# A change to a kernel

A Trainium2 kernel in raw Bass. Each change is traced through the code before it is run; then its result is given, and at the end why.

## The inputs

From the reference program:

~~~python
kernel_name = 'mk_gnn_resnorm_d1_gnn_r8_c74cbb'
_drawn_inputs = setup_inputs
def setup_inputs(seed: int=0):
    np.random.seed(seed)
    _w = jnp.asarray
    def _rec_inputs():
        import jax
        import jax.numpy as jnp
        _gk = jax.random.key(seed)
        x = -0.0003713 + 1 * jax.random.normal(jax.random.fold_in(_gk, 1), (6250, 256), jnp.float32)
        src = jax.random.randint(jax.random.fold_in(_gk, 2), (100000,), 0, 6250, jnp.int32)
        dst = jnp.minimum((6250 * jax.random.uniform(jax.random.fold_in(_gk, 3), (100000,)) ** 2.0).astype(jnp.int32), 49999)
        _o = jnp.argsort(dst, stable=True)
        src = src[_o]
        dst = dst[_o]
        edge_attr_64 = 0.000189758 + 1.00013 * jax.random.normal(jax.random.fold_in(_gk, 12), (100000, 64), jnp.float32)
        return (x, src, dst, edge_attr_64)
    x, src, dst, edge_attr_64 = _rec_inputs()
    def _L0_gnn_setup():
        import jax, jax.numpy as jnp
        import numpy as np
        N_NODES = 6250
        N_EDGES = 100000
        NODE_IN = 256
        EDGE_OUT = 64
        GLOBAL_IN = 128
        NODE_OUT = 256
        HIDDEN = 512
        N_GRAPHS = 64
        key = jax.random.key(seed)
        ks = jax.random.split(key, 8)
        x = jax.random.normal(ks[0], (N_NODES, NODE_IN), dtype=jnp.float32)
        edge_index = jax.random.randint(ks[1], (2, N_EDGES), 0, N_NODES, dtype=jnp.int64)
        edge_attr = jax.random.normal(ks[2], (N_EDGES, EDGE_OUT), dtype=jnp.float32)
        u = jax.random.normal(ks[3], (N_GRAPHS, GLOBAL_IN), dtype=jnp.float32)
        batch = jnp.sort(jax.random.randint(ks[4], (N_NODES,), 0, N_GRAPHS, dtype=jnp.int64))
        in_dim = NODE_IN + EDGE_OUT + GLOBAL_IN
        b1s = 1.0 / np.sqrt(in_dim)
        b2s = 1.0 / np.sqrt(HIDDEN)
        W1 = jax.random.uniform(ks[5], (in_dim, HIDDEN), dtype=jnp.float32, minval=-b1s, maxval=b1s)
        b1 = jnp.zeros((HIDDEN,), dtype=jnp.float32)
        W2 = jax.random.uniform(ks[6], (HIDDEN, NODE_OUT), dtype=jnp.float32, minval=-b2s, maxval=b2s)
        b2 = jnp.zeros((NODE_OUT,), dtype=jnp.float32)
        return {'x': x, 'edge_index': edge_index, 'edge_attr': edge_attr, 'u': u, 'batch': batch, 'W1': W1, 'b1': b1, 'W2': W2, 'b2': b2}
    _L0_gnn_all = _L0_gnn_setup()
    _L0_gnn_in = {k: v for k, v in _L0_gnn_all.items() if k in ('u', 'W1', 'b1', 'W2', 'b2')}
    del _L0_gnn_all
    return {'x': x, 'src': src, 'dst': dst, 'edge_attr_64': edge_attr_64, 'L0_gnn_u': _L0_gnn_in['u'], 'L0_gnn_W1': _L0_gnn_in['W1'], 'L0_gnn_b1': _L0_gnn_in['b1'], 'L0_gnn_W2': _L0_gnn_in['W2'], 'L0_gnn_b2': _L0_gnn_in['b2']}
def setup_inputs(seed=0):
    import zlib
    import numpy as np
    out = dict(_drawn_inputs(seed))
    spreads = {'L0_gnn_b1': (0.0, 0.1), 'L0_gnn_b2': (0.0, 0.1)}
    factors = {}
    for name, (base, spread) in spreads.items():
        noise = np.random.default_rng([zlib.crc32(name.encode()), seed]).standard_normal(out[name].shape)
        drawn = base * np.exp(spread * noise) if base else spread * noise
        out[name] = jnp.asarray(drawn.astype(out[name].dtype))
    for name, factor in factors.items():
        out[name] = (out[name] * factor).astype(out[name].dtype)
    return out
~~~

## The kernel

This version passes the check below. Parts that the changes do not touch are left out, as marked.

~~~python
from contextlib import ExitStack
import concourse.bass as bass
from concourse import mybir
F32 = mybir.dt.float32
BF16 = mybir.dt.bfloat16
I16 = mybir.dt.int16
I32 = mybir.dt.int32
U32 = mybir.dt.uint32
ALU = mybir.AluOpType
ACT = mybir.ActivationFunctionType
AX = mybir.AxisListType
P = 128
NODES, DIM = 6250, 256
EDGES, FEAT = 100000, 64
HID = 512
EPS = 1e-5
ROW = FEAT + 1
TILES = 5
UNITS = 4
FULL_COLS = EDGES // P
PART_ROWS = EDGES - FULL_COLS * P
PASS_TURNS = 17
TURNS = 2 * PASS_TURNS
GROUPS = [(0, 3), (3, 2)]
DIRECT = sum(count for _, count in GROUPS)
DIRECT_AT = [(0,), (1, 2), (3,), (4,)]
DIRECT_COLS = PASS_TURNS * DIRECT
POOL_COLS = FULL_COLS - DIRECT_COLS
N_END = TURNS * UNITS
END_COLS = POOL_COLS - N_END * TILES
END_UNITS = [TILES, TILES, TILES, END_COLS + 1 - 3 * TILES]
assert 0 < END_UNITS[3] <= TILES and len(END_UNITS) == UNITS and PART_ROWS > 0
ALL_UNITS = N_END + len(END_UNITS)
END_TILES = sum(END_UNITS[2:])
SRC_COLS = FULL_COLS + 1
FINAL_ORDER = [*range(END_UNITS[3], TILES), *range(END_UNITS[3])]
EARLY = 3
LATE_PIECES = [(0, 3), (3, 2)]
LATE_FROM = UNITS - 1
FIRST_TABLES = [[(s * TILES + j) % EARLY if s < LATE_FROM else j for j in range(TILES)] for s in range(UNITS)]
ZERO_DMAS = [int(j < EARLY) for j in range(TILES)]
BEFORE = [ZERO_DMAS[j] + sum(tiles.count(j) for tiles in FIRST_TABLES) - UNITS for j in range(TILES)]
SUM_TABLE = TILES - 1
HALVES = [(0, 13), (13, 12), (25, 13), (38, 12)]
OH_COLS = 13
BANK_COLS = 512 // ROW
DUP = 256.0
NP = 125
COLS = NODES // NP
TABLE_ROWS = P * COLS
XPART = 112
KX = DIM // P
KH = HID // P
PASS_COLS = COLS // 2
DENSE_TURNS = COLS // 2
PLAIN_TURNS = TURNS - DENSE_TURNS
X_PIECES = 8
X_PIECE = COLS * DIM // X_PIECES
assert X_PIECES <= PLAIN_TURNS
CHUNKS = 5
CC = COLS // CHUNKS
CHUNK_STEPS = CC // 2
STEPS = COLS // 2
PAIR = 2 * CHUNK_STEPS
PAIRS = STEPS // PAIR
CHUNK_ROW = CC * ROW
NW = 2 * NP
SAME_SLOTS = 2
SUM_SLOTS = 1
OUT_SLOTS = 4
def build(nc, x, src, attr, u, w1, b1, w2, b2, out):
    tables = [nc.dram_tensor(f"table{j}", [TABLE_ROWS, ROW], F32, kind="Internal").ap()
# ... lines 73 to 76 left out
    out_v = out.rearrange("(p c) d -> p (c d)", p=NP)
    table_v = [t.rearrange("(p c) r -> p (c r)", p=P) for t in tables]
    ctx = ExitStack()
    with ctx:
        def sb(name, shape, dt=F32):
            return ctx.enter_context(nc.sbuf_tensor(name, shape, dt))
        def pb(name, shape, dt=F32):
            return ctx.enter_context(nc.psum_tensor(name, shape, dt))
        def sem(name):
            return ctx.enter_context(nc.semaphore(name))
        ident = sb("ident", [P, P])
        same_weight = sb("same_weight", [P, P])
        spare_row = sb("spare_row", [P, 1])
        spare_i = sb("spare_i", [P, 1], I32)
        w1x = sb("w1x", [P, KX, HID])
        w1e = sb("w1e", [FEAT, HID])
        w2s = sb("w2s", [P, KH, DIM])
        b2_all = sb("b2_all", [P, DIM])
        b1_col = sb("b1_col", [P, KH])
        u_col = sb("u_col", [P, 1])
        hid_bias = sb("hid_bias", [P, KH])
        xs = sb("xs", [P, COLS * DIM])
        pre = sb("pre", [P, COLS * HID // P * NP])
        xt = sb("xt", [P, KX, NP])
        partial = sb("partial", [P, TILES * CHUNK_ROW])
        rcount = sb("rcount", [P, CC])
        stats = sb("stats", [P, 2, 2, 6])
        mv = sb("mv", [P, 2, 2, 2])
        std = sb("std", [P, 2, 2])
        rstd = sb("rstd", [P, 2, 2])
        shift = sb("shift", [P, 2, 2])
        eps_col = sb("eps_col", [P, 1])
        srcf = sb("srcf", [P, SRC_COLS])
        src_parts = w2s[:, :, :].rearrange("p k n -> p (k n)")[:, 0:POOL_COLS + 1].bitcast(BF16).rearrange(
            "p (s c) -> p s c", s=2)
        parts_unit = [sb(f"parts_unit{s}", [P, 2, TILES], BF16) for s in range(UNITS)]
        src_unit = [sb(f"src_unit{s}", [P, TILES]) for s in range(UNITS)]
        t_dup = sb("t_dup", [P, TILES])
        idx = [sb(f"idx{s}", [P, TILES], U32) for s in range(UNITS)]
        HALF = 2 * TILES
        PART_LEN = 3 * FEAT + 2
        A_PARTS = 2 * HALF * FEAT
        A_SAME = A_PARTS + HALF * PART_LEN
        A_PAY = A_SAME + TILES * P
        A_ZERO = A_PAY + UNITS * TILES * ROW
        A_IDENT = A_ZERO + P // 2
        A_END = max(A_IDENT + P // 2, 2 * (KH * NW + 2 * DIM + NW) + CHUNK_ROW)
        area = sb("area", [P, A_END])
        attr_raw = [area[:, a * HALF * FEAT:(a + 1) * HALF * FEAT].rearrange("p (t f) -> p t f", f=FEAT) for a in range(2)]
        attr_parts = [area[:, A_PARTS + a * HALF * PART_LEN // 2:A_PARTS + (a + 1) * HALF * PART_LEN // 2]
                      .bitcast(BF16).rearrange("p (t f) -> p t f", f=PART_LEN) for a in range(2)]
        same = [area[:, A_SAME + b * TILES * P // 2:A_SAME + (b + 1) * TILES * P // 2].bitcast(BF16)
                .rearrange("p (t e) -> p t e", e=P) for b in range(2)]
        payload = [area[:, A_PAY + s * TILES * ROW:A_PAY + (s + 1) * TILES * ROW].rearrange("p (t r) -> p t r", r=ROW)
                   for s in range(UNITS)]
        zeros = area[:, A_ZERO:A_IDENT].bitcast(BF16)
        ident_b = area[:, A_IDENT:A_IDENT + P // 2].bitcast(BF16)
        at = 0
        node_area = []
        for length in (KH * NW, 2 * DIM, NW, CHUNK_ROW // 2):
            node_area.append([area[:, at + b * length:at + (b + 1) * length] for b in range(2)])
            at += 2 * length
        h_s, z, aggt, _ = node_area
        acc = [sb("acc0", [P, CHUNK_ROW])[:, :], area[:, at - CHUNK_ROW:at]]
        assert at <= A_END
        x_stage = [w2s[:, :, :].rearrange("p k n -> p (k n)")[:, KH * DIM - DIM:],
                   acc[0][:, DIRECT * FEAT:DIRECT * FEAT + DIM]]
        assert POOL_COLS + 1 <= KH * DIM - DIM and DIRECT * FEAT + DIM <= CHUNK_ROW
        src_i = pre[:, 0:SRC_COLS].bitcast(I32)
        w1u = pre[:, 1024:1024 + HID]
        raw = [acc[0][:, q * FEAT:(q + count) * FEAT].rearrange("p (t f) -> p t f", f=FEAT) for q, count in GROUPS]
        parts = [sb(f"parts{g}", [P, count, PART_LEN], BF16) for g, (_, count) in enumerate(GROUPS)]
        node_of = sb("node_of", [P, OH_COLS * P], I16)
        src_direct = sb("src_direct", [P, len(HALVES), DIRECT_COLS])
        direct_sum = partial[:, 0:PASS_COLS * ROW]
        onehot = [partial[:, at:at + cols * P // 2].bitcast(BF16)
                  for at, cols in ((PASS_COLS * ROW, HALVES[0][1]),
                                   (PASS_COLS * ROW + HALVES[0][1] * P // 2, HALVES[1][1]))]
        assert PASS_COLS * (ROW + P // 2) <= TILES * CHUNK_ROW
        ps = pb("ps", [P, 8 * 512])
        rows_p = ps[:, 0:TILES * P]
        sums_p = ps[:, 2 * 512:2 * 512 + TILES * ROW]
        bias_p = ps[:, 3 * 512:3 * 512 + KH]
# ... lines 160 to 163 left out
        h_p = [ps[:, 2 * b * 512:(2 * b + 2) * 512] for b in range(2)]
        y_p = [ps[:, (4 + b) * 512:(5 + b) * 512] for b in range(2)]
        aggt_p = [ps[0:FEAT, (6 + b) * 512:(6 + b) * 512 + NW] for b in range(2)]
# ... lines 167 to 191 left out
        s_w2 = sem("s_w2")
# ... lines 193 to 195 left out
        s_staged = sem("s_staged")
# ... lines 197 to 200 left out
        s_idx = sem("s_idx")
# ... lines 202 to 204 left out
        s_xb = sem("s_xb")
        s_xt_p = sem("s_xt_p")
# ... lines 207 to 209 left out
        s_own = sem("s_own")
        s_own_dve = sem("s_own_dve")
        s_own_pe = sem("s_own_pe")
        s_part0 = [sem(f"s_part0_{j}") for j in range(TILES)]
        s_acc0 = sem("s_acc0")
        s_part = sem("s_part")
        s_acc = sem("s_acc")
        s_rc = sem("s_rc")
        s_agg = sem("s_agg")
        s_aggt_p = sem("s_aggt_p")
        s_aggt = sem("s_aggt")
        s_h_p = sem("s_h_p")
        s_hsum = sem("s_hsum")
        s_h = sem("s_h")
        s_y = sem("s_y")
        s_z = sem("s_z")
        s_stats = sem("s_stats")
        s_mv = sem("s_mv")
# ... lines 228 to 235 left out
        def _(sp):
# ... lines 237 to 245 left out
            def load_raw(i, g, first):
                q, count = GROUPS[g]
                sp.wait_ge(s_lo, i * 2 + (g + 1))
                sp.dma_start(raw[g].rearrange("p t f -> p (t f)"),
                             attr_main[:, bass.ds(first * FEAT + (POOL_COLS + q) * FEAT, count * FEAT)]
                             ).then_inc(s_raw[g], 16)
# ... lines 252 to 271 left out
            load_attr(3, 1)
            sp.dma_start(w1x[:, :, :], w1[0:DIM, :].rearrange("(k p) n -> p k n", p=P)).then_inc(s_w, 16)
            sp.dma_start(w1u, w1[DIM + FEAT:DIM + FEAT + P, :]).then_inc(s_w, 16)
            with nc.allow_non_contiguous_dma(reason="a vector down the partitions"):
                sp.dma_start(u_col[:, :], u[0, :].rearrange("(p o) -> p o", o=1)).then_inc(s_w, 16)
                sp.dma_start(b1_col[:, :], b1.rearrange("(k p) -> p k", p=P)).then_inc(s_w, 16)
            sp.dma_start(b2_all[:, :], b2.partition_broadcast(P)).then_inc(s_w, 16)
            sp.dma_start(w1e[:, :], w1[DIM:DIM + FEAT, :]).then_inc(s_w2, 16)
            def turn(i, first):
                if first is not None:
                    load_raw(i + 1, 0, first)
                sp.wait_ge(s_attr_lo, i * 2 + 1)
                load_attr(i * 2 + 2, 0)
                if first is not None:
                    load_raw(i + 1, 1, first)
                    sp.wait_ge(s_attr_lo, i * 2 + 2)
                    load_attr(i * 2 + 3, 1)
# ... lines 289 to 304 left out
            tail = attr_raw[1].rearrange("p t f -> p (t f)")
            sp.dma_start(tail[:, 0:full], attr_main[:, at:at + full]).then_inc(s_tail, 16)
            sp.dma_start(tail[0:PART_ROWS, full:full + FEAT], attr[FULL_COLS * P:EDGES, :]).then_inc(s_tail, 16)
            sp.wait_ge(s_staged, 2 * ALL_UNITS)
            sp.wait_ge(s_xt_p, COLS + 2)
            sp.wait_ge(s_xb, COLS + 2)
            sp.dma_start(w2s[:, :, :], w2.rearrange("(k p) n -> p k n", p=P)).then_inc(s_w2, 16)
            for j in FINAL_ORDER:
                uses = BEFORE[j] + N_END + sum(j < tiles for tiles in END_UNITS) + (2 if j == SUM_TABLE else 0)
                sp.wait_ge(s_table[j], 16 * uses)
                sp.dma_start(partial[:, j * CHUNK_ROW:(j + 1) * CHUNK_ROW],
                             table_v[j][:, 0:CHUNK_ROW]).then_inc(s_part0[j], 16)
            def store_step(g, b):
                sp.wait_ge(s_out, g * 2 + 2)
                for lo, hi in ((0, XPART), (XPART, NP)):
                    sp.dma_start(out_v[lo:hi, bass.ds(g * (2 * DIM), 2 * DIM)],
                                 z[b][lo:hi, :]).then_inc(s_store, 16)
                sp.wait_ge(s_store, g * 32 + 32)
                sp.sem_inc(s_stored, 1)
            sp.sem_inc(s_stored, 2)
            with sp.Fori(0, PAIRS) as m:
                for s in range(PAIR):
                    store_step(m * PAIR + s, s % 2)
            for g in range(PAIRS * PAIR, STEPS):
                store_step(g, g % 2)
        @block.gpsimd
        def _(pool):
            nc.gpsimd.iota(src_i[:, POOL_COLS:POOL_COLS + 1], pattern=[[0, 1]], base=NODES,
                           channel_multiplier=1)
            nc.gpsimd.iota(spare_i[:, :], pattern=[[0, 1]], base=NODES, channel_multiplier=1).then_inc(s_fill, 1)
            pool.sem_inc(s_sent, OUT_SLOTS - 1)
            nc.gpsimd.iota(node_of[:, :].rearrange("p (c n) -> p c n", n=P), pattern=[[1, OH_COLS], [COLS, P]], base=0,
                           channel_multiplier=0).then_inc(s_const, 1)
            nc.gpsimd.memset(eps_col[:, :], EPS).then_inc(s_const, 1)
            nc.gpsimd.memset(ident[:, :], 0.0).then_inc(s_const, 1)
            nc.gpsimd.memset(same_weight[:, :], 1.0).then_inc(s_const, 1)
# ... lines 341 to 356 left out
            def scatter_unit(n, s, passes, tiles=TILES):
                pool.wait_ge(s_idx, n + (1 + OUT_SLOTS))
                for j in range(tiles):
                    extra = passes if j == SUM_TABLE else 0
                    pool.wait_ge(s_table[j], n * 16 + 16 * (BEFORE[j] + extra))
                    scatter(s, j, j, j == tiles - 1)
# ... lines 363 to 376 left out
            def add_pass(h, units):
                pool.wait_ge(s_pass_out, (h + 1) * len(direct_p))
                pool.wait_ge(s_table[SUM_TABLE], 16 * (BEFORE[SUM_TABLE] + units + h))
                at = h * PASS_COLS * ROW
                pool.dma_start(table_v[SUM_TABLE][:, at:at + PASS_COLS * ROW], direct_sum,
                               accum_op=ALU.add).then_inc(s_table[SUM_TABLE], 16)
            scatter_turns(1, PASS_TURNS, 0)
            add_pass(0, PASS_TURNS * UNITS)
            scatter_turns(PASS_TURNS, 2 * PASS_TURNS, 1)
            add_pass(1, TURNS * UNITS)
            for s, tiles in enumerate(END_UNITS):
                scatter_unit(N_END + s, s, 2, tiles)
            def add_tables(k, b):
                pool.wait_ge(s_aggt_p, k * CHUNK_STEPS + CHUNK_STEPS)
                for j in range(1, TILES):
                    if j > 1:
                        pool.wait_ge(s_acc, (k - 1) * (TILES - 1) + (j - 1))
                    nc.gpsimd.tensor_tensor(acc[b], partial[:, 0:CHUNK_ROW] if j == 1 else acc[b],
                                            partial[:, j * CHUNK_ROW:(j + 1) * CHUNK_ROW],
                                            ALU.add).then_inc(s_acc, 1)
            def load_chunk(k):
                if k > 1:
                    pool.wait_ge(s_acc, (k - 1) * (TILES - 1))
                for j in range(TILES):
                    pool.dma_start(partial[:, j * CHUNK_ROW:(j + 1) * CHUNK_ROW],
                                   table_v[j][:, bass.ds(k * CHUNK_ROW, CHUNK_ROW)]).then_inc(s_part, 16)
            pool.wait_ge(s_acc0, TILES - 1)
            for k in range(1, CHUNKS):
                load_chunk(k)
                pool.wait_ge(s_part, k * (16 * TILES))
                add_tables(k, k % 2)
        @block.scalar
        def _(act):
            act.sem_inc(s_pay, SUM_SLOTS)
            act.sem_inc(s_xt, 1)
            act.wait_ge(s_srcf, 4)
            def stage(n, s, tiles=TILES):
                act.wait_ge(s_idx, n + 1)
                first = n * TILES
                nc.scalar.copy(src_unit[s][:, 0:tiles], srcf[:, bass.ds(first, tiles)]).then_inc(s_staged, 1)
                nc.scalar.copy(parts_unit[s][:, :, 0:tiles], src_parts[:, :, bass.ds(first, tiles)]).then_inc(s_staged, 1)
            def evacuate(n, s, tiles=TILES):
                act.wait_ge(s_sent, n + 1)
                act.wait_ge(s_sums, n + (1 + SAME_SLOTS))
                nc.scalar.copy(payload[s][:, 0:tiles, :], sums_p[:, 0:tiles * ROW].rearrange("p (t r) -> p t r", r=ROW)
                               ).then_inc(s_pay, 1)
# ... lines 423 to 430 left out
            def attr_high(k, a, loaded, tiles=HALF, first=False):
                if tiles == HALF:
                    act.wait_ge(s_attr[a], loaded * 16)
                else:
                    act.wait_ge(s_tail, 2 * 16)
                if not first:
                    act.wait_ge(s_sums, k * 2)
                nc.scalar.copy(attr_parts[a][:, 0:tiles, 0:FEAT], attr_raw[a][:, 0:tiles, :]).then_inc(s_attr_hi, 1)
            def attr_middle(k, a, tiles=HALF):
                act.wait_ge(s_attr_rest, k + 1)
                nc.scalar.copy(attr_parts[a][:, 0:tiles, FEAT + 2:2 * FEAT + 2],
                               attr_raw[a][:, 0:tiles, :]).then_inc(s_attr_mid, 1)
# ... lines 443 to 505 left out
                    attr_high(2 * TURNS + 1, 1, TURNS + 1, END_TILES)
                    attr_middle(2 * TURNS + 1, 1, END_TILES)
                evacuate(N_END + s, s, tiles)
            act.sem_inc(s_aggt, 2)
            def save_aggt(g, b):
                act.wait_ge(s_aggt_p, g + (1 + PAIR))
                act.wait_ge(s_h_p, g + 1)
                nc.scalar.copy(aggt[b][0:FEAT, :], aggt_p[b]).then_inc(s_aggt, 1)
            def relu(g, b):
                act.wait_ge(s_hsum, g * 2 + (2 + 4))
                nc.scalar.activation(h_s[b], h_s[b], ACT.Relu).then_inc(s_h, 1)
            def normalize(g, b):
                act.wait_ge(s_mv, g * 2 + 2)
                nc.scalar.activation(std[0:NP, b, :], mv[0:NP, b, :, 1], ACT.Sqrt,
                                     bias=eps_col[0:NP, :]).then_inc(s_std, 1)
                act.wait_ge(s_shift, g + 1)
                for c in range(2):
                    nc.scalar.activation(z[b][0:NP, c * DIM:(c + 1) * DIM], z[b][0:NP, c * DIM:(c + 1) * DIM],
                                         ACT.Identity, scale=rstd[0:NP, b, c:c + 1],
                                         bias=shift[0:NP, b, c:c + 1]).then_inc(s_out, 1)
            def step(g, b, left=STEPS):
                if left > 2:
                    save_aggt(g + 2, b)
                if left > 1:
                    relu(g + 1, 1 - b)
                normalize(g, b)
# ... lines 532 to 540 left out
        def _(pe):
# ... lines 542 to 640 left out
            for s, tiles in enumerate(END_UNITS):
                add_up(N_END + s, s, 2 * TURNS + s // 2, tiles)
                if s + 1 < len(END_UNITS):
                    spread(N_END + s + 1, s + 1, END_UNITS[s + 1])
            pe.wait_ge(s_pay, ALL_UNITS + SUM_SLOTS)
            pe.wait_ge(s_pre, COLS + 1)
            pe.wait_ge(s_pass_out, 2 * len(direct_p))
            pe.wait_ge(s_w2, 2 * 16)
            pe.sem_inc(s_h_p, 2)
            pe.sem_inc(s_y, 2)
            def transpose_means(g, b, s):
                pe.wait_ge(s_aggt, g + 1)
                pe.sem_inc(s_own_pe, 1)
                means = acc[s // CHUNK_STEPS % 2].rearrange("p (c r) -> p c r", r=ROW)
                for c in range(2):
                    last = nc.tensor.transpose(aggt_p[b][:, c * NP:(c + 1) * NP],
                                               means[0:NP, s % CHUNK_STEPS * 2 + c, 0:FEAT], ident[0:NP, 0:NP])
                last.then_inc(s_aggt_p, 1)
            def first_layer_edges(g, b):
                pe.wait_ge(s_aggt, g + 3)
                pe.wait_ge(s_hsum, g * 2 + 2)
                for k in range(KH):
                    at = k // 2 * 512 + k % 2 * NW
                    last = nc.tensor.matmul(h_p[b][:, at:at + NW], w1e[:, k * P:(k + 1) * P],
                                            aggt[b][0:FEAT, :], start=True, stop=True)
                last.then_inc(s_h_p, 1)
            def second_layer(g, b):
                pe.wait_ge(s_h, g + 1)
                pe.wait_ge(s_z, g * 2 + 2)
                for c in range(2):
                    for k in range(KH):
                        at = k * NW + c * NP
                        last = nc.tensor.matmul(y_p[b][0:NP, c * DIM:(c + 1) * DIM], h_s[b][:, at:at + NP],
                                                w2s[:, k, :], start=(k == 0), stop=(k == KH - 1))
                last.then_inc(s_y, 1)
            def step(m, s, left=STEPS):
                g = m * PAIR + s
                b = s % 2
                if left > 2:
                    ahead = s + 2
                    if ahead % CHUNK_STEPS == 0:
                        pe.wait_ge(s_agg, m * 2 + (ahead // CHUNK_STEPS + 1))
                    transpose_means(g + 2, b, ahead)
                if left > 1:
                    first_layer_edges(g + 1, 1 - b)
                second_layer(g, b)
# ... lines 687 to 696 left out
        def _(dve):
# ... lines 698 to 729 left out
            def choose_rows(n, s, tiles=TILES):
                dve.wait_ge(s_pay, n + (1 + SUM_SLOTS))
                nc.vector.tensor_scalar(t_dup[:, 0:tiles].unsqueeze(2), payload[s][:, 0:tiles, FEAT:ROW], DUP,
                                        spare_row[:, 0:1], ALU.is_ge, ALU.mult).then_inc(s_dup, 1)
                dve.wait_ge(s_dup, n + 1)
                nc.vector.tensor_tensor(idx[s][:, 0:tiles], t_dup[:, 0:tiles], src_unit[s][:, 0:tiles],
                                        ALU.max).then_inc(s_idx, 1)
# ... lines 737 to 740 left out
            def save_pre(d):
                dve.wait_ge(s_pre_p, d + 2)
                nc.vector.tensor_tensor(pre[:, bass.ds(d * (KH * NP), KH * NP)].rearrange("p (k n) -> p k n", n=NP),
                                        pre_p.rearrange("p (k n) -> p k n", n=NP),
                                        hid_bias[:, :].unsqueeze(2).to_broadcast([P, KH, NP]),
                                        ALU.add).then_inc(s_pre, 1)
            def attr_rest(k, a, tiles=HALF):
                dve.wait_ge(s_attr_hi, k + 1)
                nc.vector.tensor_tensor(attr_raw[a][:, 0:tiles, :], attr_raw[a][:, 0:tiles, :],
                                        attr_parts[a][:, 0:tiles, 0:FEAT], ALU.subtract).then_inc(s_attr_rest, 1)
            def attr_low(k, a, tiles=HALF):
                dve.wait_ge(s_attr_mid, k + 1)
                nc.vector.tensor_tensor(attr_parts[a][:, 0:tiles, 2 * FEAT + 2:PART_LEN], attr_raw[a][:, 0:tiles, :],
                                        attr_parts[a][:, 0:tiles, FEAT + 2:2 * FEAT + 2],
                                        ALU.subtract).then_inc(s_attr_lo, 1)
            def rest(i, g):
                dve.wait_ge(s_hi, i * 2 + (g + 1))
                nc.vector.tensor_tensor(raw[g], raw[g], parts[g][:, :, 0:FEAT], ALU.subtract).then_inc(s_rest, 1)
# ... lines 759 to 762 left out
            def find_nodes(i, q, first, h0):
                for h in range(2):
                    n = HALVES[h0 + h][1] * P
                    dve.wait_ge(s_used, i * (2 * DIRECT) + (2 * q + h + 2 * DIRECT - 1))
                    nc.vector.tensor_scalar(onehot[h][:, 0:n], node_of[:, 0:n],
                                            src_direct[:, h0 + h, bass.ds(first + q, 1)], None,
                                            ALU.is_equal).then_inc(s_onehot, 1)
            def turn(i, d, first, h0=0, last=False):
                n = i * UNITS
                for s in range(UNITS):
                    weigh(n + s, s)
                    find_nodes(i, DIRECT_AT[s][0], first, h0)
                    choose_rows(n + s, s)
                    k, a = i * 2 + (s // 2 + 1), 1 - s // 2
                    m, g = (i, 1) if s < 2 else (i + 1, 0)
                    (attr_low if s % 2 else attr_rest)(k, a)
# ... lines 779 to 783 left out
                        find_nodes(i, q, first, h0)
                    if d is not None and s % 2 == 1:
                        save_pre(d + s // 2)
            attr_rest(0, 0)
            rest(0, 0)
            attr_low(0, 0)
            low_part(0, 0)
# ... lines 791 to 793 left out
            dve.wait_ge(s_bias_p, 1)
            nc.vector.tensor_tensor(hid_bias[:, :], bias_p, b1_col[:, :], ALU.add).then_inc(s_bias, 1)
            dve.wait_ge(s_bias, 1)
            with dve.Fori(PLAIN_TURNS, PASS_TURNS) as i:
# ... lines 798 to 801 left out
            dve.wait_ge(s_attr_lo, 2 * TURNS)
            nc.vector.memset(attr_raw[1][:, END_TILES - 1, :], 0.0).then_inc(s_tail0, 1)
            for s, tiles in enumerate(END_UNITS):
                weigh(N_END + s, s, tiles)
# ... lines 806 to 808 left out
                choose_rows(N_END + s, s, tiles)
            dve.sem_inc(s_hsum, 4)
            dve.sem_inc(s_z, 4)
            def part(j):
                return partial[:, j * CHUNK_ROW:(j + 1) * CHUNK_ROW]
            def chunk_means(k, b):
                rows = acc[b].rearrange("p (c r) -> p c r", r=ROW)
                nc.vector.tensor_scalar(rcount[:, :].unsqueeze(2), rows[:, :, FEAT:ROW], 1.0, None,
                                        ALU.max).then_inc(s_rc, 1)
                dve.wait_ge(s_rc, k * 2 + 1)
                nc.vector.reciprocal(rcount[:, :], rcount[:, :]).then_inc(s_rc, 1)
                dve.wait_ge(s_rc, k * 2 + 2)
                nc.vector.tensor_tensor(rows[:, :, 0:FEAT], rows[:, :, 0:FEAT],
                                        rcount[:, :].unsqueeze(2).to_broadcast([P, CC, FEAT]),
                                        ALU.mult).then_inc(s_agg, 1)
            def hidden_sum(g, b):
                dve.wait_ge(s_h_p, g + 3)
                dve.wait_ge(s_y, g + 1)
                both = pre[:, bass.ds(g * (2 * KH * NP), 2 * KH * NP)].rearrange("p (c k n) -> p k c n", c=2, n=NP)
                for r in range(2):
                    nc.vector.tensor_tensor(
                        h_s[b][:, r * 2 * NW:(r + 1) * 2 * NW].rearrange("p (k c n) -> p k c n", k=2, c=2),
                        h_p[b][:, r * 512:r * 512 + 2 * NW].rearrange("p (k c n) -> p k c n", k=2, c=2),
                        both[:, 2 * r:2 * r + 2, :, :], ALU.add).then_inc(s_hsum, 1)
            def layer_norm(g, b):
                dve.wait_ge(s_y, g + 3)
                dve.wait_ge(s_stored, g + 1)
                for c in range(2):
                    nc.vector.tensor_tensor(z[b][0:NP, c * DIM:(c + 1) * DIM], y_p[b][0:NP, c * DIM:(c + 1) * DIM],
                                            xs[0:NP, bass.ds(g * (2 * DIM) + c * DIM, DIM)],
                                            ALU.add).then_inc(s_z, 1)
                dve.wait_ge(s_z, g * 2 + (2 + 4))
                for c in range(2):
                    nc.vector.bn_stats(stats[0:NP, b, c, :], z[b][0:NP, c * DIM:(c + 1) * DIM]).then_inc(s_stats, 1)
                dve.wait_ge(s_stats, g * 2 + 2)
                dve.sem_inc(s_own_dve, 1)
                for c in range(2):
                    nc.vector.bn_aggr(mv[0:NP, b, c, :], stats[0:NP, b, c, :]).then_inc(s_mv, 1)
                dve.wait_ge(s_std, g + 1)
                nc.vector.reciprocal(rstd[0:NP, b, :], std[0:NP, b, :]).then_inc(s_rstd, 1)
                dve.wait_ge(s_rstd, g + 1)
                nc.vector.scalar_tensor_tensor(shift[0:NP, b, :], mv[0:NP, b, :, 0], -1.0, rstd[0:NP, b, :],
                                               ALU.mult, ALU.mult).then_inc(s_shift, 1)
            def step(m, s, left=STEPS):
                g = m * PAIR + s
                if left > 1:
                    hidden_sum(g + 1, (s + 1) % 2)
                if s % CHUNK_STEPS == 1 and left > CHUNK_STEPS:
                    k = s // CHUNK_STEPS + 1
                    dve.wait_ge(s_acc, (m * 2 + k) * (TILES - 1))
                    chunk_means(m * 2 + k, k % 2)
                layer_norm(g, s % 2)
            a, b, *others = FINAL_ORDER
            dve.wait_ge(s_part0[a], 16)
            dve.wait_ge(s_part0[b], 16)
            nc.vector.tensor_tensor(acc[0], part(a), part(b), ALU.add).then_inc(s_acc0, 1)
            for n, j in enumerate(others):
                dve.wait_ge(s_part0[j], 16)
                dve.wait_ge(s_acc0, n + 1)
                nc.vector.tensor_tensor(acc[0], acc[0], part(j), ALU.add).then_inc(s_acc0, 1)
            dve.wait_ge(s_acc0, TILES - 1)
            chunk_means(0, 0)
            hidden_sum(0, 0)
            with dve.Fori(0, PAIRS) as m:
                for s in range(PAIR):
                    step(m, s)
            for g in range(PAIRS * PAIR, STEPS):
                step(PAIRS, g - PAIRS * PAIR, STEPS - g)
_INS = ["x", "src", "edge_attr_64", "L0_gnn_u", "L0_gnn_W1", "L0_gnn_b1", "L0_gnn_W2", "L0_gnn_b2"]
def kernel(**inputs):
# ... lines 879 to 884 left out
    for name in _INS:
        a = _np.ascontiguousarray(inputs[name])
        arrays[f"in_{name}"] = a
        args.append(nc.dram_tensor(f"in_{name}", a.shape, _mybir.dt.from_np(a.dtype), kind="ExternalInput").ap())
    out = nc.dram_tensor("out_0", (NODES, DIM), F32, kind="ExternalOutput").ap()
# ... lines 890 to 893 left out
~~~

## The check

Each version is built for the chip and then run in the instruction-level simulator with its race detector on. The run must end, and the outputs must be finite and agree with the reference within bounds. A version can fail by a data race, a semaphore race, a deadlock, NaN or inf, wrong values, a read of memory that it has not written, or a refusal by the build. The simulator fills memory that was never written with NaN and refuses most reads of bytes that still belong to an earlier tile. The race detector takes semaphore waits and drains, with what follows from them, as order. Queue order serves between TensorE's matmuls and transposes, except in the row-tile case below; on another engine it does not order a compute instruction's write after an earlier compute instruction's read, whatever the distance. It also counts as data races, when nothing orders them, two engines on one PSUM bank and 32-partition quadrant, reads included; two matmuls from different row tiles of one tiling mode into one bank and quadrant; and two Pool instructions in which different Q7 cores both read or both write the same 16 partitions, the cores being counted from each operand's start partition. A wait on an engine's compute instruction covers its earlier compute instructions. Most reads of SBUF or PSUM bytes last written under another tensor's name are refused, padding included.

## Change 1, to the kernel above

~~~diff
--- before.py
+++ after.py
@@ -2,6 +2,7 @@
 import concourse.bass as bass
 from concourse import mybir
 F32 = mybir.dt.float32
+F32R = mybir.dt.float32r
 BF16 = mybir.dt.bfloat16
 I16 = mybir.dt.int16
 I32 = mybir.dt.int32
@@ -77,27 +78,25 @@
     out_v = out.rearrange("(p c) d -> p (c d)", p=NP)
     table_v = [t.rearrange("(p c) r -> p (c r)", p=P) for t in tables]
     ctx = ExitStack()
+    edge_ctx = ExitStack()
     with ctx:
         def sb(name, shape, dt=F32):
             return ctx.enter_context(nc.sbuf_tensor(name, shape, dt))
+        def edge_sb(name, shape, dt=F32):
+            return edge_ctx.enter_context(nc.sbuf_tensor(name, shape, dt))
         def pb(name, shape, dt=F32):
             return ctx.enter_context(nc.psum_tensor(name, shape, dt))
         def sem(name):
             return ctx.enter_context(nc.semaphore(name))
         ident = sb("ident", [P, P])
-        same_weight = sb("same_weight", [P, P])
         spare_row = sb("spare_row", [P, 1])
         spare_i = sb("spare_i", [P, 1], I32)
-        w1x = sb("w1x", [P, KX, HID])
-        w1e = sb("w1e", [FEAT, HID])
-        w2s = sb("w2s", [P, KH, DIM])
         b2_all = sb("b2_all", [P, DIM])
         b1_col = sb("b1_col", [P, KH])
         u_col = sb("u_col", [P, 1])
         hid_bias = sb("hid_bias", [P, KH])
         xs = sb("xs", [P, COLS * DIM])
         pre = sb("pre", [P, COLS * HID // P * NP])
-        xt = sb("xt", [P, KX, NP])
         partial = sb("partial", [P, TILES * CHUNK_ROW])
         rcount = sb("rcount", [P, CC])
         stats = sb("stats", [P, 2, 2, 6])
@@ -106,53 +105,47 @@
         rstd = sb("rstd", [P, 2, 2])
         shift = sb("shift", [P, 2, 2])
         eps_col = sb("eps_col", [P, 1])
-        srcf = sb("srcf", [P, SRC_COLS])
-        src_parts = w2s[:, :, :].rearrange("p k n -> p (k n)")[:, 0:POOL_COLS + 1].bitcast(BF16).rearrange(
-            "p (s c) -> p s c", s=2)
-        parts_unit = [sb(f"parts_unit{s}", [P, 2, TILES], BF16) for s in range(UNITS)]
-        src_unit = [sb(f"src_unit{s}", [P, TILES]) for s in range(UNITS)]
-        t_dup = sb("t_dup", [P, TILES])
-        idx = [sb(f"idx{s}", [P, TILES], U32) for s in range(UNITS)]
+        acc = [sb("acc0", [P, CHUNK_ROW])[:, :], None]
+        same_weight = edge_sb("same_weight", [P, P])
+        w1x = edge_sb("w1x", [P, KX, HID])
+        xt = edge_sb("xt", [P, KX, NP])
+        srcf = edge_sb("srcf", [P, SRC_COLS])
+        src_parts = edge_sb("src_parts", [P, 2, POOL_COLS + 1], BF16)
+        parts_unit = [edge_sb(f"parts_unit{s}", [P, 2, TILES], BF16) for s in range(UNITS)]
+        src_unit = [edge_sb(f"src_unit{s}", [P, TILES]) for s in range(UNITS)]
+        t_dup = edge_sb("t_dup", [P, TILES])
+        zeros = edge_sb("zeros", [P, P], BF16)[:, :]
+        ident_b = edge_sb("ident_b", [P, P], BF16)[:, :]
         HALF = 2 * TILES
         PART_LEN = 3 * FEAT + 2
-        A_PARTS = 2 * HALF * FEAT
-        A_SAME = A_PARTS + HALF * PART_LEN
-        A_PAY = A_SAME + TILES * P
-        A_ZERO = A_PAY + UNITS * TILES * ROW
-        A_IDENT = A_ZERO + P // 2
-        A_END = max(A_IDENT + P // 2, 2 * (KH * NW + 2 * DIM + NW) + CHUNK_ROW)
-        area = sb("area", [P, A_END])
-        attr_raw = [area[:, a * HALF * FEAT:(a + 1) * HALF * FEAT].rearrange("p (t f) -> p t f", f=FEAT) for a in range(2)]
-        attr_parts = [area[:, A_PARTS + a * HALF * PART_LEN // 2:A_PARTS + (a + 1) * HALF * PART_LEN // 2]
-                      .bitcast(BF16).rearrange("p (t f) -> p t f", f=PART_LEN) for a in range(2)]
-        same = [area[:, A_SAME + b * TILES * P // 2:A_SAME + (b + 1) * TILES * P // 2].bitcast(BF16)
-                .rearrange("p (t e) -> p t e", e=P) for b in range(2)]
-        payload = [area[:, A_PAY + s * TILES * ROW:A_PAY + (s + 1) * TILES * ROW].rearrange("p (t r) -> p t r", r=ROW)
-                   for s in range(UNITS)]
-        zeros = area[:, A_ZERO:A_IDENT].bitcast(BF16)
-        ident_b = area[:, A_IDENT:A_IDENT + P // 2].bitcast(BF16)
-        at = 0
-        node_area = []
-        for length in (KH * NW, 2 * DIM, NW, CHUNK_ROW // 2):
-            node_area.append([area[:, at + b * length:at + (b + 1) * length] for b in range(2)])
-            at += 2 * length
-        h_s, z, aggt, _ = node_area
-        acc = [sb("acc0", [P, CHUNK_ROW])[:, :], area[:, at - CHUNK_ROW:at]]
-        assert at <= A_END
-        x_stage = [w2s[:, :, :].rearrange("p k n -> p (k n)")[:, KH * DIM - DIM:],
-                   acc[0][:, DIRECT * FEAT:DIRECT * FEAT + DIM]]
-        assert POOL_COLS + 1 <= KH * DIM - DIM and DIRECT * FEAT + DIM <= CHUNK_ROW
+        attr_raw = [edge_sb(f"attr_raw{a}", [P, HALF, FEAT])[:, :, :] for a in range(2)]
+        attr_parts = [edge_sb(f"attr_parts{a}", [P, HALF, PART_LEN], BF16) for a in range(2)]
+        same = [edge_sb(f"same{b}", [P, TILES, P], BF16) for b in range(2)]
+        raw = [acc[0][:, q * FEAT:(q + count) * FEAT].rearrange("p (t f) -> p t f", f=FEAT) for q, count in GROUPS]
+        parts = [edge_sb(f"parts{g}", [P, count, PART_LEN], BF16) for g, (_, count) in enumerate(GROUPS)]
+        node_of = edge_sb("node_of", [P, OH_COLS * P], I16)
+        src_direct = edge_sb("src_direct", [P, len(HALVES), DIRECT_COLS])
+        x_stage = [edge_sb("x_stage0", [P, DIM])[:, :], acc[0][:, DIRECT * FEAT:DIRECT * FEAT + DIM]]
+        assert DIRECT * FEAT + DIM <= CHUNK_ROW
+        payload = [edge_sb(f"payload{s}", [P, TILES, ROW]) for s in range(UNITS)]
+        idx = [edge_sb(f"idx{s}", [P, TILES], U32) for s in range(UNITS)]
+        edge_ctx.close()
         src_i = pre[:, 0:SRC_COLS].bitcast(I32)
         w1u = pre[:, 1024:1024 + HID]
-        raw = [acc[0][:, q * FEAT:(q + count) * FEAT].rearrange("p (t f) -> p t f", f=FEAT) for q, count in GROUPS]
-        parts = [sb(f"parts{g}", [P, count, PART_LEN], BF16) for g, (_, count) in enumerate(GROUPS)]
-        node_of = sb("node_of", [P, OH_COLS * P], I16)
-        src_direct = sb("src_direct", [P, len(HALVES), DIRECT_COLS])
         direct_sum = partial[:, 0:PASS_COLS * ROW]
         onehot = [partial[:, at:at + cols * P // 2].bitcast(BF16)
                   for at, cols in ((PASS_COLS * ROW, HALVES[0][1]),
                                    (PASS_COLS * ROW + HALVES[0][1] * P // 2, HALVES[1][1]))]
         assert PASS_COLS * (ROW + P // 2) <= TILES * CHUNK_ROW
+        z_both = sb("z", [P, 2 * 2 * DIM])
+        z = [z_both[:, b * 2 * DIM:(b + 1) * 2 * DIM] for b in range(2)]
+        w2_raw = z_both[:, :]
+        w1e_raw = acc[0][0:FEAT, 0:HID]
+        w2r = [sb(f"w2_{part}", [P, KH * DIM], F32R) for part in ("high", "low")]
+        w1er = [sb(f"w1e_{part}", [FEAT, HID], F32R) for part in ("high", "low")]
+        aggt = [[sb(f"aggt{b}_{part}", [FEAT, NW], F32R) for part in ("high", "low")] for b in range(2)]
+        acc[1] = sb("acc1", [P, CHUNK_ROW])[:, :]
+        h_r = [[sb(f"h{b}_{part}", [P, KH * NW], F32R) for part in ("high", "low")] for b in range(2)]
         ps = pb("ps", [P, 8 * 512])
         rows_p = ps[:, 0:TILES * P]
         sums_p = ps[:, 2 * 512:2 * 512 + TILES * ROW]
@@ -210,6 +203,7 @@
         s_own = sem("s_own")
         s_own_dve = sem("s_own_dve")
         s_own_pe = sem("s_own_pe")
+        s_own_act = sem("s_own_act")
         s_part0 = [sem(f"s_part0_{j}") for j in range(TILES)]
         s_acc0 = sem("s_acc0")
         s_part = sem("s_part")
@@ -218,9 +212,14 @@
         s_agg = sem("s_agg")
         s_aggt_p = sem("s_aggt_p")
         s_aggt = sem("s_aggt")
+        s_aggt_lo = sem("s_aggt_lo")
         s_h_p = sem("s_h_p")
         s_hsum = sem("s_hsum")
         s_h = sem("s_h")
+        s_relu = sem("s_relu")
+        s_h_lo = sem("s_h_lo")
+        s_w_hi = sem("s_w_hi")
+        s_w_lo = sem("s_w_lo")
         s_y = sem("s_y")
         s_z = sem("s_z")
         s_stats = sem("s_stats")
@@ -276,7 +275,6 @@
                 sp.dma_start(u_col[:, :], u[0, :].rearrange("(p o) -> p o", o=1)).then_inc(s_w, 16)
                 sp.dma_start(b1_col[:, :], b1.rearrange("(k p) -> p k", p=P)).then_inc(s_w, 16)
             sp.dma_start(b2_all[:, :], b2.partition_broadcast(P)).then_inc(s_w, 16)
-            sp.dma_start(w1e[:, :], w1[DIM:DIM + FEAT, :]).then_inc(s_w2, 16)
             def turn(i, first):
                 if first is not None:
                     load_raw(i + 1, 0, first)
@@ -305,10 +303,10 @@
             tail = attr_raw[1].rearrange("p t f -> p (t f)")
             sp.dma_start(tail[:, 0:full], attr_main[:, at:at + full]).then_inc(s_tail, 16)
             sp.dma_start(tail[0:PART_ROWS, full:full + FEAT], attr[FULL_COLS * P:EDGES, :]).then_inc(s_tail, 16)
-            sp.wait_ge(s_staged, 2 * ALL_UNITS)
-            sp.wait_ge(s_xt_p, COLS + 2)
-            sp.wait_ge(s_xb, COLS + 2)
-            sp.dma_start(w2s[:, :, :], w2.rearrange("(k p) n -> p k n", p=P)).then_inc(s_w2, 16)
+            sp.wait_ge(s_idx, ALL_UNITS + OUT_SLOTS)
+            sp.dma_start(w1e_raw, w1[DIM:DIM + FEAT, :]).then_inc(s_w2, 16)
+            sp.dma_start(w2_raw.rearrange("p (k n) -> p k n", n=DIM), w2.rearrange("(k p) n -> p k n", p=P)
+                         ).then_inc(s_w2, 16)
             for j in FINAL_ORDER:
                 uses = BEFORE[j] + N_END + sum(j < tiles for tiles in END_UNITS) + (2 if j == SUM_TABLE else 0)
                 sp.wait_ge(s_table[j], 16 * uses)
@@ -321,11 +319,19 @@
                                  z[b][lo:hi, :]).then_inc(s_store, 16)
                 sp.wait_ge(s_store, g * 32 + 32)
                 sp.sem_inc(s_stored, 1)
+            def load_chunk(k):
+                if k == 1:
+                    sp.wait_ge(s_acc0, TILES - 1)
+                else:
+                    sp.wait_ge(s_acc, (k - 1) * (TILES - 1))
+                for j in range(TILES):
+                    sp.dma_start(partial[:, j * CHUNK_ROW:(j + 1) * CHUNK_ROW],
+                                 table_v[j][:, k * CHUNK_ROW:(k + 1) * CHUNK_ROW]).then_inc(s_part, 16)
             sp.sem_inc(s_stored, 2)
-            with sp.Fori(0, PAIRS) as m:
-                for s in range(PAIR):
-                    store_step(m * PAIR + s, s % 2)
-            for g in range(PAIRS * PAIR, STEPS):
+            load_chunk(1)
+            for g in range(STEPS):
+                if g % CHUNK_STEPS == 1 and g // CHUNK_STEPS + 2 < CHUNKS:
+                    load_chunk(g // CHUNK_STEPS + 2)
                 store_step(g, g % 2)
         @block.gpsimd
         def _(pool):
@@ -386,25 +392,32 @@
             add_pass(1, TURNS * UNITS)
             for s, tiles in enumerate(END_UNITS):
                 scatter_unit(N_END + s, s, 2, tiles)
-            def add_tables(k, b):
-                pool.wait_ge(s_aggt_p, k * CHUNK_STEPS + CHUNK_STEPS)
-                for j in range(1, TILES):
-                    if j > 1:
-                        pool.wait_ge(s_acc, (k - 1) * (TILES - 1) + (j - 1))
-                    nc.gpsimd.tensor_tensor(acc[b], partial[:, 0:CHUNK_ROW] if j == 1 else acc[b],
-                                            partial[:, j * CHUNK_ROW:(j + 1) * CHUNK_ROW],
-                                            ALU.add).then_inc(s_acc, 1)
-            def load_chunk(k):
-                if k > 1:
-                    pool.wait_ge(s_acc, (k - 1) * (TILES - 1))
-                for j in range(TILES):
-                    pool.dma_start(partial[:, j * CHUNK_ROW:(j + 1) * CHUNK_ROW],
-                                   table_v[j][:, bass.ds(k * CHUNK_ROW, CHUNK_ROW)]).then_inc(s_part, 16)
-            pool.wait_ge(s_acc0, TILES - 1)
-            for k in range(1, CHUNKS):
-                load_chunk(k)
-                pool.wait_ge(s_part, k * (16 * TILES))
-                add_tables(k, k % 2)
+            def add_table(k, j):
+                if j == 1:
+                    pool.wait_ge(s_part, k * (16 * TILES))
+                    pool.wait_ge(s_aggt_p, k * CHUNK_STEPS + CHUNK_STEPS)
+                else:
+                    pool.wait_ge(s_acc, (k - 1) * (TILES - 1) + (j - 1))
+                nc.gpsimd.tensor_tensor(acc[k % 2], partial[:, 0:CHUNK_ROW] if j == 1 else acc[k % 2],
+                                        partial[:, j * CHUNK_ROW:(j + 1) * CHUNK_ROW], ALU.add).then_inc(s_acc, 1)
+            def low_hidden(g, b):
+                for c in range(2):
+                    at, end = c * KH * NP, (c + 1) * KH * NP
+                    pool.wait_ge(s_relu, g * 2 + c + 1)
+                    nc.gpsimd.tensor_tensor(h_r[b][1][:, at:end], pre[:, g * KH * NW + at:g * KH * NW + end],
+                                            h_r[b][0][:, at:end].bitcast(F32), ALU.subtract).then_inc(s_h_lo, 1)
+            pool.sem_inc(s_h_lo, 4)
+            low_hidden(0, 0)
+            for g in range(STEPS - 1):
+                low_hidden(g + 1, (g + 1) % 2)
+                q, t = g // CHUNK_STEPS, g % CHUNK_STEPS
+                if g < 2:
+                    add_table(1, 2 * g + 1)
+                    add_table(1, 2 * g + 2)
+                elif t == 0 and q + 1 < CHUNKS:
+                    add_table(q + 1, TILES - 1)
+                elif t >= 2 and q + 2 < CHUNKS:
+                    add_table(q + 2, t - 1)
         @block.scalar
         def _(act):
             act.sem_inc(s_pay, SUM_SLOTS)
@@ -506,14 +519,23 @@
                     attr_high(2 * TURNS + 1, 1, TURNS + 1, END_TILES)
                     attr_middle(2 * TURNS + 1, 1, END_TILES)
                 evacuate(N_END + s, s, tiles)
-            act.sem_inc(s_aggt, 2)
+            act.wait_ge(s_w2, 2 * 16)
+            nc.scalar.copy(w1er[0][:, :], w1e_raw).then_inc(s_w_hi, 1)
+            nc.scalar.copy(w2r[0][:, :], w2_raw).then_inc(s_w_hi, 1)
             def save_aggt(g, b):
                 act.wait_ge(s_aggt_p, g + (1 + PAIR))
                 act.wait_ge(s_h_p, g + 1)
-                nc.scalar.copy(aggt[b][0:FEAT, :], aggt_p[b]).then_inc(s_aggt, 1)
+                nc.scalar.copy(aggt[b][0][:, :], aggt_p[b]).then_inc(s_aggt, 1)
             def relu(g, b):
                 act.wait_ge(s_hsum, g * 2 + (2 + 4))
-                nc.scalar.activation(h_s[b], h_s[b], ACT.Relu).then_inc(s_h, 1)
+                act.wait_ge(s_y, g + 1)
+                act.sem_inc(s_own_act, 1)
+                nc.scalar.activation(h_r[b][0][:, :], pre[:, bass.ds(g * (KH * NW), KH * NW)], ACT.Relu).then_inc(s_h, 1)
+                act.wait_ge(s_h, g + 1)
+                act.sem_inc(s_own_act, 1)
+                for c in range(2):
+                    column = pre[:, bass.ds(g * (KH * NW) + c * (KH * NP), KH * NP)]
+                    nc.scalar.activation(column, column, ACT.Relu).then_inc(s_relu, 1)
             def normalize(g, b):
                 act.wait_ge(s_mv, g * 2 + 2)
                 nc.scalar.activation(std[0:NP, b, :], mv[0:NP, b, :, 1], ACT.Sqrt,
@@ -645,11 +667,11 @@
             pe.wait_ge(s_pay, ALL_UNITS + SUM_SLOTS)
             pe.wait_ge(s_pre, COLS + 1)
             pe.wait_ge(s_pass_out, 2 * len(direct_p))
-            pe.wait_ge(s_w2, 2 * 16)
+            pe.wait_ge(s_w_lo, 2)
             pe.sem_inc(s_h_p, 2)
             pe.sem_inc(s_y, 2)
             def transpose_means(g, b, s):
-                pe.wait_ge(s_aggt, g + 1)
+                pe.wait_ge(s_aggt_lo, g + 1)
                 pe.sem_inc(s_own_pe, 1)
                 means = acc[s // CHUNK_STEPS % 2].rearrange("p (c r) -> p c r", r=ROW)
                 for c in range(2):
@@ -657,21 +679,28 @@
                                                means[0:NP, s % CHUNK_STEPS * 2 + c, 0:FEAT], ident[0:NP, 0:NP])
                 last.then_inc(s_aggt_p, 1)
             def first_layer_edges(g, b):
-                pe.wait_ge(s_aggt, g + 3)
+                pe.wait_ge(s_aggt_lo, g + 3)
                 pe.wait_ge(s_hsum, g * 2 + 2)
                 for k in range(KH):
                     at = k // 2 * 512 + k % 2 * NW
-                    last = nc.tensor.matmul(h_p[b][:, at:at + NW], w1e[:, k * P:(k + 1) * P],
-                                            aggt[b][0:FEAT, :], start=True, stop=True)
+                    for w_part, part in ((0, 0), (1, 0), (0, 1)):
+                        last = nc.tensor.matmul(h_p[b][:, at:at + NW], w1er[w_part][:, k * P:(k + 1) * P],
+                                                aggt[b][part][:, :], start=(w_part == part == 0), stop=(part == 1))
                 last.then_inc(s_h_p, 1)
             def second_layer(g, b):
                 pe.wait_ge(s_h, g + 1)
                 pe.wait_ge(s_z, g * 2 + 2)
                 for c in range(2):
-                    for k in range(KH):
-                        at = k * NW + c * NP
-                        last = nc.tensor.matmul(y_p[b][0:NP, c * DIM:(c + 1) * DIM], h_s[b][:, at:at + NP],
-                                                w2s[:, k, :], start=(k == 0), stop=(k == KH - 1))
+                    for part in range(2):
+                        if part == 1:
+                            pe.wait_ge(s_h_lo, g * 2 + (c + 1 + 4))
+                        for k in range(KH):
+                            at = (c * KH + k) * NP
+                            for w_part in range(2 - part):
+                                last = nc.tensor.matmul(y_p[b][0:NP, c * DIM:(c + 1) * DIM],
+                                                        h_r[b][part][:, at:at + NP],
+                                                        w2r[w_part][:, k * DIM:(k + 1) * DIM],
+                                                        start=(part == k == w_part == 0), stop=(part == 1 and k == KH - 1))
                 last.then_inc(s_y, 1)
             def step(m, s, left=STEPS):
                 g = m * PAIR + s
@@ -772,7 +801,6 @@
                 for s in range(UNITS):
                     weigh(n + s, s)
                     find_nodes(i, DIRECT_AT[s][0], first, h0)
-                    choose_rows(n + s, s)
                     k, a = i * 2 + (s // 2 + 1), 1 - s // 2
                     m, g = (i, 1) if s < 2 else (i + 1, 0)
                     (attr_low if s % 2 else attr_rest)(k, a)
@@ -784,6 +812,7 @@
                         find_nodes(i, q, first, h0)
                     if d is not None and s % 2 == 1:
                         save_pre(d + s // 2)
+                    choose_rows(n + s, s)
             attr_rest(0, 0)
             rest(0, 0)
             attr_low(0, 0)
@@ -809,6 +838,10 @@
                 choose_rows(N_END + s, s, tiles)
             dve.sem_inc(s_hsum, 4)
             dve.sem_inc(s_z, 4)
+            dve.sem_inc(s_aggt_lo, 2)
+            for n, (low, whole, high) in enumerate(((w1er[1], w1e_raw, w1er[0]), (w2r[1], w2_raw, w2r[0]))):
+                dve.wait_ge(s_w_hi, n + 1)
+                nc.vector.tensor_tensor(low[:, :], whole, high[:, :].bitcast(F32), ALU.subtract).then_inc(s_w_lo, 1)
             def part(j):
                 return partial[:, j * CHUNK_ROW:(j + 1) * CHUNK_ROW]
             def chunk_means(k, b):
@@ -823,13 +856,16 @@
                                         ALU.mult).then_inc(s_agg, 1)
             def hidden_sum(g, b):
                 dve.wait_ge(s_h_p, g + 3)
-                dve.wait_ge(s_y, g + 1)
                 both = pre[:, bass.ds(g * (2 * KH * NP), 2 * KH * NP)].rearrange("p (c k n) -> p k c n", c=2, n=NP)
                 for r in range(2):
                     nc.vector.tensor_tensor(
-                        h_s[b][:, r * 2 * NW:(r + 1) * 2 * NW].rearrange("p (k c n) -> p k c n", k=2, c=2),
+                        both[:, 2 * r:2 * r + 2, :, :],
                         h_p[b][:, r * 512:r * 512 + 2 * NW].rearrange("p (k c n) -> p k c n", k=2, c=2),
                         both[:, 2 * r:2 * r + 2, :, :], ALU.add).then_inc(s_hsum, 1)
+            def low_means(g, b):
+                dve.wait_ge(s_aggt, g + 1)
+                nc.vector.tensor_tensor(aggt[b][1][:, :], aggt_p[b], aggt[b][0][:, :].bitcast(F32),
+                                        ALU.subtract).then_inc(s_aggt_lo, 1)
             def layer_norm(g, b):
                 dve.wait_ge(s_y, g + 3)
                 dve.wait_ge(s_stored, g + 1)
@@ -853,11 +889,14 @@
                 g = m * PAIR + s
                 if left > 1:
                     hidden_sum(g + 1, (s + 1) % 2)
-                if s % CHUNK_STEPS == 1 and left > CHUNK_STEPS:
+                if s % CHUNK_STEPS == 2 and left > CHUNK_STEPS:
                     k = s // CHUNK_STEPS + 1
                     dve.wait_ge(s_acc, (m * 2 + k) * (TILES - 1))
                     chunk_means(m * 2 + k, k % 2)
+                if left > 2:
+                    low_means(g + 2, s % 2)
                 layer_norm(g, s % 2)
+            dve.wait_ge(s_w_lo, 2)
             a, b, *others = FINAL_ORDER
             dve.wait_ge(s_part0[a], 16)
             dve.wait_ge(s_part0[b], 16)
@@ -868,6 +907,8 @@
                 nc.vector.tensor_tensor(acc[0], acc[0], part(j), ALU.add).then_inc(s_acc0, 1)
             dve.wait_ge(s_acc0, TILES - 1)
             chunk_means(0, 0)
+            low_means(0, 0)
+            low_means(1, 1)
             hidden_sum(0, 0)
             with dve.Fori(0, PAIRS) as m:
                 for s in range(PAIR):
~~~

### Trace

1. The hunks, in order.
- `F32R` is added.
- Allocation: edge-phase tensors move to `edge_ctx`, which is closed. `z_both`, `w2r`, `w1er`, `aggt`, `acc1` and `h_r` are allocated afterwards. `w2_raw` is `z_both`; `w1e_raw` is `acc[0][0:64, 0:512]`.
- New semaphores: `s_own_act`, `s_aggt_lo`, `s_relu`, `s_h_lo`, `s_w_hi`, `s_w_lo`.
- SP: the early `w1e` load goes. Waits on `s_staged`, `s_xt_p` and `s_xb` are replaced by one on `s_idx`, ahead of both weight loads.
- SP: `load_chunk` moves here from Pool; the store loop is unrolled.
- Pool: `add_table` and `low_hidden` are interleaved.
- ACT: high weight copies, `save_aggt` into `aggt[b][0]`, `relu` into `h_r[b][0]` and in place in `pre`; `sem_inc(s_aggt, 2)` goes.
- PE: waits move to `s_w_lo` and `s_aggt_lo`; three fp32r products per block.
- DVE: `choose_rows` moves to the end of the unit; low weight parts; `hidden_sum` in place without its `s_y` wait; `low_means`; `chunk_means` at `s % 5 == 2`.

2. Constants. `FULL_COLS` = 781, `DIRECT_COLS` = 85, `POOL_COLS` = 696, `N_END` = 136, `END_UNITS` = [5, 5, 5, 2], `ALL_UNITS` = 140, `CHUNK_ROW` = 650, `STEPS` = 25, `NW` = 250.

3. Does SBUF hold it? Persistent bytes per partition: `xs` 51200, `pre` 100000, `partial` 13000, `acc0` 2600, `b2_all` 1024, `ident` 512, small ones about 250; total about 168,590.
Edge tensors: 512 + 4096 + 1000 + 3128 + 2788 + 80 + 80 + 20 + 256 + 256 + 5120 + 7760 + 2560 + 1940 + 3328 + 1360 + 1024 + 5200 + 80 = 40,588. The peak is about 209,180 against about 208 KiB, leaving some 3.6 KB for alignment. Node tensors: 4096 + 8192 + 4096 + 4000 + 2600 + 16000 = 38,984, which is smaller. Both phases fit.

4. What overlays what? This assumes freed space is handed out again in order from the same base; offsets ignore padding.
- `z_both` 0-4096: `same_weight`, most of `w1x`.
- `w2_high` 4096-8192: end of `w1x`, `xt`, `srcf`.
- `w2_low` 8192-12288: end of `srcf`, `src_parts`, `parts_unit`, `src_unit`, `t_dup`, `zeros`, `ident_b`, start of `attr_raw0`.
- `w1er` 12288-16384: `attr_raw`.
- `aggt` 16384-20384 and `acc1` to 22984: `attr_raw1`, `attr_parts`.
- `h_r` 22984-38984: `attr_parts1`, `same`, `parts`, `node_of`, `src_direct`, `x_stage0`, and `payload` from 35308: `payload0`, `payload1` and most of `payload2` (37908-39208).
`idx` lies beyond 38984.

5. SP weight loads. `sp.wait_ge(s_idx, 144)` is the last `choose_rows`, given the offset of 4 implied by `scatter_unit`'s `n + (1 + OUT_SLOTS)`. It covers every earlier DVE instruction: `weigh` reads, `rest` on `raw`, and `save_pre(49)`, which waited on `s_pre_p` and so on PE's reads of `w1x`. It also follows `s_pay` for the last `evacuate`, which covers earlier ACT reads and the last `add_up` on PE. The three removed waits are implied by this chain for the printed readers. `add_b2`, `weigh`, `stage_x`, `scatter`, `close_pass` and the prologues of ACT and PE are left out.

6. `s_w2`: two DMAs give 32, and ACT waits for `2 * 16`, so no partial count can pass. The high copies follow the loads, which follow `s_idx` = 144, so `xt`, `srcf` and `attr_raw` have no reader left. DVE's low parts wait on `s_w_hi` 1 and 2. `dve.wait_ge(s_w_lo, 2)` precedes the overwrite of `acc[0]` and the first `z` write, and covers ACT's reads of both raw areas through `s_w_hi`.

7. Do scatter DMAs still read `payload` when `h_r[1][1]` (34984-38984) is written? Pool writes it in `low_hidden(1, 1)`, after `s_relu`, `s_hsum`, `chunk_means(0, 0)` and `s_acc0` = 4. Those adds waited on every `s_part0[j]`, and SP issued each load after `s_table[j]` reached its final count. All scatters are complete, so this closes.

8. Names. Each byte of `w2r`, `w1er`, `aggt`, `h_r`, `acc1` and `z` is written under its tensor's own name before it is read: `h_r` columns 0-1000 in halves of 500, `aggt` 64 x 250, `z` by DMA. `low_hidden` reads `pre` after `s_relu` `2g+c+1`, and that ACT instruction follows the wait on `s_h`.

9. PSUM. `aggt_p[b]` (banks 6, 7): ACT reads, then DVE after `s_aggt >= g+1`; with the pre-increment gone, `save_aggt(g)` makes it g+1. `transpose_means(g)` waits on `s_aggt_lo >= g+1`, which with the offset 2 is `low_means(g-2)`, the last reader of that bank. For g = 2 that is 3, given by `low_means(0)`. `low_means(g)` overwrites `aggt[b][1]`, read by `first_layer_edges(g-2)`; `save_aggt` waited on `s_h_p >= g+1`, which closes it. In `y_p`, group c = 0 finishes before c = 1 starts. The Trainium skill, "PSUM — Partial Sum Buffer", states that a start flag clears bits and not data, so finished columns survive.

10. `h_r` reuse. `relu(g)` waits on `s_y >= g+1`, which is `second_layer(g-2)`; Pool inherits it. `second_layer(g)` waits on `s_h_lo >= 2g+c+5`: 5 for g = 0, c = 0; 54 for g = 24, c = 1; Pool gives 4 + 50 = 54. Layout `(c*KH + k)*NP` matches `pre`'s (c k n).

11. Chunks and possible cycles. Pool adds: chunk 1 at g = 0, 1; chunk 2 at g = 2, 3, 4, 5; chunk 3 at 7, 8, 9, 10; chunk 4 at 12, 13, 14, 15. SP loads chunk 2 before store 1 (`s_acc` 4), chunk 3 before store 6 (8), chunk 4 before store 11 (12).
`add_table(2, 1)` needs `s_aggt_p >= 15`, transpose 4, issued in PE step 2, and store 0. It comes after `low_hidden(3)`, and neither needs later Pool work.
DVE step 2 waits on `s_acc` 4; step 7 waits on 8, given after `low_hidden(6)`, which needs `hidden_sum(6)` from DVE step 5; step 17 waits on 16, with `m*2 + k` = 4. PE waits on `s_agg` 2 at step 3. No cycle appears.
`s_part` is waited on at 80, 160, 240 and 320, and each next load waits for the adds, so the counts cannot mix. `load_chunk(1)` follows the `s_part0` DMAs through `s_acc0`.

12. Does the later `choose_rows` block the edge loop? `stage(n)` waits on `s_idx >= n+1`, four units back, and `evacuate` on `s_sent`, also with slack. The DVE work now ahead of it waits, among others, on `s_attr_hi`, `s_used` and `s_pre_p`, whose positions on ACT and PE are left out; no cycle follows from the printed lines.

13. Operand legality. fp32r tensors are written by ACT, DVE and Pool, never by a DMA, so no cast is asked of SP. Pool touches SBUF only, from partition 0. The moving widths are 250 and 256. `second_layer` uses a stationary fp32r operand of 125 columns at multiples of 500 bytes. The Trainium skill, "PSUM — Partial Sum Buffer", says float32r matmuls force the full column group; on odd widths, or on fp32r outputs from Pool, the Trainium skill does not say. This stays open. Numerically, high plus low with only low x low dropped keeps near-fp32 accuracy.

14. Weighing. No printed line yields a certain fault. The riskiest new access is the `w2_raw` DMA over `same_weight` and `w1x`, closed by `sp.wait_ge(s_idx, ALL_UNITS + OUT_SLOTS)`. The open risks, in order, are a build refusal of an fp32r operand, a race with a left-out reader, and a cycle from the moved `choose_rows`. The forecast is a pass, with moderate confidence.

Verdict before the run: it passes the check (chance of passing: 52 in 100).

### Result

The version passed the check.

## Why change 1 passed

A near version failed with a data race:

~~~text
RaceCondition: Single-core race (core 0)
WRITE(acc0) without proper synchronization with prior op READ(acc0) which is DVE instruction #1711, but this WRITE is only synchronized with DVE instructions through #1710.
Prior Instruction I-5711 : DVE TensorTensor wait:S[s_w_hi]>=1 out=[dt.float32r@w1e_low_set:[[512, 64], [1, 512]]] in=[dt.float32@acc0_set:[[650, 64], [1, 512]], dt.float32@w1e_high_set:[[512, 64], [1, 512]]] op=AluOpType.subtract  update:S[s_w_lo]++1
[cut]
~~~

From that version to this one:

~~~diff
--- before.py
+++ after.py
@@ -204,4 +204,5 @@
         s_own_dve = sem("s_own_dve")
         s_own_pe = sem("s_own_pe")
+        s_own_act = sem("s_own_act")
         s_part0 = [sem(f"s_part0_{j}") for j in range(TILES)]
         s_acc0 = sem("s_acc0")
@@ -529,5 +530,8 @@
                 act.wait_ge(s_hsum, g * 2 + (2 + 4))
                 act.wait_ge(s_y, g + 1)
+                act.sem_inc(s_own_act, 1)
                 nc.scalar.activation(h_r[b][0][:, :], pre[:, bass.ds(g * (KH * NW), KH * NW)], ACT.Relu).then_inc(s_h, 1)
+                act.wait_ge(s_h, g + 1)
+                act.sem_inc(s_own_act, 1)
                 for c in range(2):
                     column = pre[:, bass.ds(g * (KH * NW) + c * (KH * NP), KH * NP)]
@@ -893,4 +897,5 @@
                     low_means(g + 2, s % 2)
                 layer_norm(g, s % 2)
+            dve.wait_ge(s_w_lo, 2)
             a, b, *others = FINAL_ORDER
             dve.wait_ge(s_part0[a], 16)
~~~

The tightest spot is the reuse of `acc[0]`. The change sets `w1e_raw = acc[0][0:FEAT, 0:HID]`, and DVE reads it in the subtraction that writes `w1er[1]`. Shortly after, DVE overwrites the same bytes with `nc.vector.tensor_tensor(acc[0], part(a), part(b), ALU.add)`. The check's rule decides the case: off TensorE, queue order does not order a write after an earlier read, whatever the distance.

The line that keeps it right is `dve.wait_ge(s_w_lo, 2)`, placed before that add. Both subtractions increment `s_w_lo`, so 2 covers the read of `w1e_raw` and of `w2_raw`, and through `s_w_hi` the ACT copies too.

The near version lacks that line. It also lacks `act.wait_ge(s_h, g + 1)` ahead of `relu`'s in-place writes of `pre`, and the `s_own_act` lines, which the message does not concern. Its message names READ(acc0) by I-5711, DVE #1711, which has out `w1e_low` and updates `s_w_lo`, against a WRITE(acc0) synchronized only through #1710. The write is cut from the message; it is likely the first `acc[0]` add. Its waits on `s_part0` follow SP's wait on `s_idx`, which reaches only the last `choose_rows`, likely #1710.

The kernel before the change had no such read, since `w1e` was its own tensor. A chip run is not shown: not run.

The trace in hindsight. Step 6 decided it: it named `dve.wait_ge(s_w_lo, 2)` as preceding the overwrite of `acc[0]`, the pair the near run shows racing. Step 14 ranked the `w2_raw` DMA as riskiest instead. No step's conclusion is found false, but step 8's "halves of 500" holds only for the low parts of `h_r`: ACT writes all 1000 columns of each high part in one activation.

Step 4 rested on a guessed allocation order, and step 7's overlap with it. Steps 5 and 12 rested on left-out lines (`weigh`, `scatter`, the prologues); the offset 4 on `s_idx` was inferred.

The pass settles, for the build and the simulator, the 125-column fp32r stationary operand, fp32r outputs from Pool, the SBUF fit, the left-out readers and the moved `choose_rows`. It settles nothing about the chip.

To carry over. When a change stages data in a buffer that the same engine later overwrites, as with `w1e_raw` in `acc[0]`, look for a semaphore wait on the last read before the overwrite. Under this check, queue order on DVE does not count for it.
